# A change to a kernel

A Trainium2 kernel in raw Bass for eight cores. Each change is traced through the code before it is run; then its result is given, and at the end why.

## The inputs

From the reference program:

~~~python
kernel_name = 'mk_decoder_preln_d2_seqx_r8_c76c82'
~~~

The reference program's inputs, by name, type and shape, before any split over the cores:

~~~text
x: float32 [4, 256, 256]
ctx_512: float32 [4, 1601, 64]
L0_attn_W_qkvz: float32 [256, 12288]
L0_attn_W_ba: float32 [256, 64]
L0_attn_conv_w: float32 [8192, 4]
L0_attn_dt_bias: float32 [32]
L0_attn_A_log: float32 [32]
L0_attn_norm_weight: float32 [128]
L0_attn_W_out: float32 [4096, 256]
L0_xattn_Wq: float32 [2048, 256]
L0_xattn_w_kc_q: float32 [16, 128, 192]
L0_xattn_w_kc_kv: float32 [16, 128, 64]
L0_xattn_W_qr: float32 [16, 192, 64]
L0_xattn_W_kr: float32 [16, 64, 64]
L0_xattn_Wo: float32 [256, 2048]
L0_ffn_w_gate: float32 [1024, 256]
L0_ffn_w_up: float32 [1024, 256]
L0_ffn_w_down: float32 [256, 1024]
L1_attn_Wq: float32 [256, 256]
L1_attn_Wk: float32 [64, 256]
L1_attn_Wv: float32 [64, 256]
L1_attn_Wp: float32 [256, 256]
L1_xattn_Wq: float32 [256, 256]
L1_xattn_Wkv_expand: float32 [512, 64]
L1_xattn_Wout: float32 [256, 256]
L1_ffn_gate_weight: float32 [64, 256]
L1_ffn_w_gate: float32 [64, 256, 96]
L1_ffn_w_up: float32 [64, 256, 96]
L1_ffn_w_down: float32 [64, 96, 256]
~~~

## The kernel

This version passes the check below. Parts that the changes do not touch are left out, as marked.

~~~python
from contextlib import ExitStack
import concourse.bass as bass
import concourse.mybir as mybir
F32, BF16 = mybir.dt.float32, mybir.dt.bfloat16
ALU = mybir.AluOpType
ACT = mybir.ActivationFunctionType
AX_X = mybir.AxisListType.X
P = 128
CORES = 8
B, SEQ, D = 4, 256, 256
KD = D // P
C = SEQ // P
OWN = C - 1
HALVES = CORES // B
BANK = 512
NEG = -3.0e38
class Shared:
    def __init__(self, nc, ctx):
        self.nc, self.ctx = nc, ctx
        self.x = self.sb("x", [P, C, D])
        self.xnT = self.sb("xnT", [P, KD, SEQ])
        self.ident = self.sb("ident", [P, 4, P])
        self.neghalf = self.sb("neghalf", [P, 16])
        self.sems = []
        self.bank = ctx.enter_context(nc.psum_tensor("bank", [P, 8, BANK], F32))
    def sb(self, name, shape):
        return self.ctx.enter_context(self.nc.sbuf_tensor(name, shape, F32))
    def sem(self, name):
        self.sems.append(self.nc.alloc_semaphore(name=name))
        return self.sems[-1]
    def end_layer(self):
        self.nc.clear_and_free_semaphores(self.sems)
        self.nc.all_engine_barrier()
        self.sems = []
def start(nc, m, x, ident4, fetch, fetch_small):
    s_load = m.sem("st_load")
    with nc.Block() as block:
        @block.sync
# ... lines 39 to 49 stand in the diff
def layer_norm(nc, m, tag, tiles, fetch=None):
    s_stat, s_mv, s_eps, s_rstd, s_xn, s_tr, s_copied = (
        m.sem(f"{tag}_{n}") for n in ("stat", "mv", "eps", "rstd", "xn", "tr", "copied"))
    n, t0 = len(tiles), tiles[0]
    with ExitStack() as tmp:
        def sb(name, shape):
            return tmp.enter_context(nc.sbuf_tensor(f"{tag}_{name}", shape, F32))
        stat, mv = sb("stats", [P, C, 6]), sb("meanvar", [P, C, 2])
        vare, rstd = sb("vare", [P, C]), sb("rstdv", [P, C])
        xn = sb("xnorm", [P, C, D])
        with nc.Block() as block:
            if fetch is not None:
                @block.sync
                def _(sp):
                    fetch(sp)
            @block.vector
            def _(dve):
                for t in tiles:
                    nc.vector.bn_stats(stat[:, t, :], m.x[:, t, :]).then_inc(s_stat, 1)
                for j, t in enumerate(tiles):
                    dve.wait_ge(s_stat, j + 1)
                    nc.vector.bn_aggr(mv[:, t, :], stat[:, t, :]).then_inc(s_mv, 1)
                dve.wait_ge(s_mv, n)
                nc.vector.tensor_scalar(vare[:, t0:t0 + n], mv[:, t0:t0 + n, 1], 1e-5, None, ALU.add).then_inc(s_eps, 1)
                dve.wait_ge(s_rstd, 1)
                for t in tiles:
# ... lines 76 to 98 left out
HK, GR, HW = 16, 2, P
HV = HK * GR
TAPS = 4
J = 4
ROUNDS = HK // J
NT = J * C
QKV = (2 + GR) * HW
ZW = GR * HW
POOL = {"w": KD * J * QKV, "raw": (2 + GR) * J * (TAPS - 1 + SEQ), "ct0": (2 + GR) * J * SEQ, "z0": NT * GR * HW,
        "wz": KD * J * ZW}
class Pool:
    def __init__(self, m):
        self.t = m.sb("pool", [P, sum(POOL.values())])
    def part(self, name):
        names = list(POOL)
        at = sum(POOL[n] for n in names[:names.index(name)])
        return self.t[:, at:at + POOL[name]]
class DeltaGates:
    ROWS = ROUNDS * GR * C * J
    def __init__(self, nc, m, ctx, d, gates):
        self.nc, self.m, self.d, self.gates = nc, m, d, gates
        self.s = {n: m.sem(f"dg_{n}") for n in (
            "in ba t beta abs rl ex u den ln e0 num dd rd n2 lp sp ea g al cum eg out lay turned p0 r1 p1 r2").split()}
        def sb(name, shape, dt=F32):
            return ctx.enter_context(nc.sbuf_tensor(f"dg_{name}", shape, dt))
        self.w = sb("w", [P, KD, 2 * HV])
        self.dt, self.alog, self.ea = sb("dt", [P, HV]), sb("alog", [P, HV]), sb("ea", [P, HV])
        self.upper = sb("upper", [P, P])
        (self.t, self.beta, self.ab, self.rl, self.ex, self.u, self.den, self.ln, self.e0, self.sp, self.g, self.al,
         self.eg) = (sb(n, [P, C, HV]) for n in "t beta ab rl ex u den ln e0 sp g al eg".split())
        self.lay = sb("lay", [P, ROUNDS, C, GR, J])
        self.parts = sb("parts", [self.ROWS, 3, P], BF16)
        self.rest = sb("rest", [self.ROWS, 2, P])
# ... lines 132 to 143 stand in the diff
        for n in range(C):
            for k in range(KD):
                last = nc.tensor.matmul(m.bank[:, 0, 2 * HV * n:2 * HV * n + 2 * HV], m.xnT[:, k, P * n:P * n + P],
                                        self.w[:, k, :], start=(k == 0), stop=(k == KD - 1))
        last.then_inc(self.s["ba"], 1)
    def tensor_sums(self, pe):
        pe.wait_ge(self.s["g"], 1)
        self.nc.tensor.matmul(self.m.bank[:, 7, 0:C * HV], self.upper[:], self.g[:].rearrange("p t h -> p (t h)"),
                              start=True, stop=True).then_inc(self.s["cum"], 1)
    def tensor_rows(self, pe):
        pe.wait_ge(self.s["lay"], C + 1)
        self.nc.tensor.transpose(self.turned, self.lay[:].rearrange("p e c r j -> p (e c r j)"),
                                 self.m.ident[:, 0, :]).then_inc(self.s["turned"], 1)
    def vector(self, dve):
        v, s = self.nc.vector, self.s
        t, ab, ex, u, den, e0, ln = self.t, self.ab, self.ex, self.u, self.den, self.e0, self.ln
        dve.wait_ge(s["in"], 64)
        dve.wait_ge(s["beta"], 1)
        v.tensor_tensor(t[:], self.ba[:, :, 1, :], self.dt[:].unsqueeze(1).to_broadcast([P, C, HV]), ALU.add).then_inc(s["t"], 1)
        dve.wait_ge(s["t"], 1)
        v.scalar_tensor_tensor(out=ab[:], in0=t[:], scalar=-1.0, in1=t[:], op0=ALU.mult, op1=ALU.max).then_inc(s["abs"], 1)
        v.tensor_scalar(self.rl[:], t[:], 0.0, None, ALU.max).then_inc(s["rl"], 1)
        dve.wait_ge(s["ex"], 1)
        v.tensor_scalar(u[:], ex[:], 1.0, None, ALU.add).then_inc(s["u"], 1)
        dve.wait_ge(s["u"], 1)
        v.tensor_scalar(den[:], u[:], 1.0, None, ALU.subtract).then_inc(s["den"], 1)
# ... lines 170 to 184 left out
        v.tensor_tensor(self.sp[:], ln[:], self.rl[:], ALU.add).then_inc(s["sp"], 1)
# ... lines 186 to 200 left out
        for q, a in enumerate((self.beta, self.eg)):
            for c in range(C):
                v.tensor_copy(self.gates[:, :, q, c::C, :],
                              a[:, c, :].rearrange("p (e j r) -> p e j r", j=J, r=GR)).then_inc(s["out"], 1)
    def scalar(self, act):
        a, s = self.nc.scalar, self.s
        act.wait_ge(s["ba"], 1)
        a.activation(self.beta[:], self.ba[:, :, 0, :], ACT.Sigmoid).then_inc(s["beta"], 1)
        act.wait_ge(s["in"], 64)
        a.activation(self.ea[:], self.alog[:], ACT.Exp).then_inc(s["ea"], 1)
        act.wait_ge(s["abs"], 1)
        a.activation(self.ex[:], self.ab[:], ACT.Exp, scale=-1.0).then_inc(s["ex"], 1)
        act.wait_ge(s["u"], 1)
        a.activation(self.ln[:], self.u[:], ACT.Ln).then_inc(s["ln"], 1)
        act.wait_ge(s["g"], 1)
        a.activation(self.al[:], self.g[:], ACT.Exp, scale=-1.0).then_inc(s["al"], 1)
        act.wait_ge(s["cum"], 1)
        a.activation(self.eg[:], self.cum, ACT.Exp, scale=-1.0).then_inc(s["eg"], 1)
        act.wait_ge(s["turned"], 1)
        a.activation(self.parts[:, 0], self.turned, ACT.Copy).then_inc(s["p0"], 1)
class Count:
    def __init__(self, sem, names):
        self.sem, self.n = sem, len(names)
        self.index = {name: k for k, name in enumerate(names)}
        assert len(self.index) == self.n
    def credit(self):
        return 2 * self.n
    def after(self, e, name):
# ... lines 229 to 248 stand in the diff
    PR = GR * J // 2
    BLOCKS = [(r, t) for r in range(2) for t in range(2)]
    CH = range(2 + GR)
    NCH = len(CH)
    FRONT = [("kk", c) for c in range(C)] + [("qk", c) for c in range(C)] + [("k",)]
    def two(*name):
        return [name + (c, bank) for c in range(C) for bank in range(2)]
    PJ = [("p", ch, hf) for ch in CH for hf in range(2)]
    FRONT += [("v", g) for g in range(4)] + [("n", c) for c in range(C)] + PJ[:2] + [("pad", 0)] + PJ[2:4]
    FILL = dict(zip(range(1, TOP), PJ[4:] + [("z", 0)]))
    LEVEL_JOBS = two("y", 0)
    for l in range(1, TOP):
        LEVEL_JOBS += two("t1", l) + two("x", l) + [FILL[l], ("pad", l)] + two("y", l)
    LEVEL_JOBS += [("t1", TOP, c) for c in range(C)] + two("x", TOP)
    TAIL = [(n, h) for n in ("u0", "s", "o0", "ks", "qs") for h in range(GR)] + [("z", 1), ("u1", 0), ("u1", 1), ("z", 2)]
    TAIL += [("o1", 0), ("o1", 1), ("sr",)] + [("xt", 0, h) for h in range(GR)] + [("z", 3), ("ss",), ("out", 0), ("out", 1)]
    TAIL += [("a", g) for g in range(2)]
    TAIL += [("xt", 1, h) for h in range(GR)] + [("a", g) for g in range(2, 4)] + [("out", 2), ("out", 3)]
    ZJ = [("z", q) for q in range(4)]
    SUMS = [("sr",), ("ss",)] + [("a", g) for g in range(4)]
    PROJ = PJ + ZJ + SUMS
    RING = FRONT + LEVEL_JOBS + TAIL
    RING += [("pad", TOP + n) for n in range(-len(RING) % 8)]
    assert len(RING) % 8 == 0
    FOLD_A = dict(enumerate([PJ[0], PJ[2]] + [FILL[l] for l in range(1, TOP)] + [("z", 1)]))
    FOLD_B = dict(enumerate([PJ[3]] + [("pad", l) for l in range(1, TOP)] + [("z", 2), ("sr",), ("z", 3)], 1))
    assert list(FOLD_A) == list(range(fold.PAIRS)) and list(FOLD_B) == list(range(1, fold.STEPS))
    FOLD_READ = {job: (fold.read_a, i + 1) for i, job in FOLD_A.items()}
    FOLD_READ.update((job, (fold.read_b, i)) for i, job in FOLD_B.items())
    EARLY = 2
    V_PROJ = [("conv", ch, i, j) for ch in CH for i in range(1, TAPS) for j in range(J)]
    A_PROJ = [("raw", ch, hf) for ch in CH for hf in range(2)]
# ... lines 281 to 283 left out
    V = [n for c in range(C) for n in [("n", h, c) for h in range(GR)] + [("w0", c)]]
    V += [("a", h, c) for c in range(C) for h in range(GR)]
    V += [("x0", c) for c in range(C)] + [("kd", h) for h in range(GR)] + [("v", g) for g in range(4)]
    V_AHEAD = ["ss"] + [("e", g) for g in range(4)]
    for l in range(1, TOP):
        V += [("t1", l, c) for c in range(C)] + [("x", l, c) for c in range(C)]
    V += [("t1", TOP, c) for c in range(C)] + ["yd"]
    V += [("u0", h) for h in range(GR)] + [("o0", h) for h in range(GR)] + [("ks", h) for h in range(GR)]
    V += [("qs", h) for h in range(GR)] + [(n, 0, h) for h in range(GR) for n in ("r2", "ms")]
    V += [("u1", h) for h in range(GR)] + [("o1", h) for h in range(GR)]
    V += [(n, 1, h) for h in range(GR) for n in ("r2", "ms")] + [("x+", q) for q in range(4)]
    A = [("y", l, c) for l in range(TOP) for c in range(C)]
    A.insert(A.index(("y", 4, 0)), "zs")
    A += ["yd"]
    A += [("y", TOP, c) for c in range(C)] + [("s", h) for h in range(GR)]
    A += [(n, c, h) for c in range(C) for n in ("sq", "xt") for h in range(GR)]
    G_AHEAD = ["r", "nk", "rq", "r2", "c2"] + [("ec", g) for g in range(4)]
    G = ["xi"] + [("r", h) for h in range(GR)]
    G += [(n, 0, h) for h in range(GR) for n in ("rp", "xn")]
    G += [("xg", h) for h in range(GR)] + [(n, 1, h) for h in range(GR) for n in ("rp", "xn")]
    MAT = [j for j in RING if j not in PROJ and j[0] != "pad"]
    pj, vj, aj = (Count(m.sem(f"dn_proj_{n}"), s) for n, s in (("pe", PJ + ZJ), ("dve", V_PROJ), ("act", A_PROJ)))
    qj = Count(m.sem("dn_sums_pe"), SUMS)
    pm, vm, am, gm = (Count(m.sem(f"dn_mat_{n}"), s) for n, s in (("pe", MAT), ("dve", V), ("act", A), ("pool", G)))
    zj = Count(m.sem("dn_gate_act"), ZJ)
    gh = Count(m.sem("dn_ahead_act"), AHEAD)
# ... lines 310 to 317 stand in the diff
        if n == "k":
            return vm, ("kd", 1)
        if n in ("kk", "qk"):
            return vm, ("n" if n == "kk" else "a", GR - 1, job[1])
        if n == "n":
            return vm, ("x0", job[1])
        if n in ("t1", "x") and job[1] < TOP:
            return vm, job[:3]
        if job[:2] == ("y", TOP - 1):
            return (am if job[2] == 0 else vm), "yd"
        if n == "y":
            return am, job[:3]
        if job[:2] == ("x", TOP):
            return am, ("y", TOP, job[2])
        if n in ("s", "xt"):
            return am, job
        if n == "out":
            return vm, ("x+", job[1])
        return vm, job
    FIRST = dict(zip(PJ + ZJ, [1, 2, 3, 4, 5, 6, 7, 0, 1, 2, 3, 4]))
    def bank_of(job):
        return RING.index(job) % 8
    def bank_in(e, job):
        return FIRST[job] if first(e) else bank_of(job)
    fold.bank_a = {i: bank_of(job) for i, job in FOLD_A.items()}
    fold.bank_b = {i: bank_of(job) for i, job in FOLD_B.items()}
    def rounds(eng, front, project, rest, gates_ahead):
        project(0, 0)
        gates_ahead(0, 0)
        for e in range(ROUNDS):
            front(e, e % 2)
            if not last_round(e):
                project(e + 1, 1 - e % 2)
            rest(e, e % 2)
    def first(e):
        return e == 0
    def last_round(e):
        return e == ROUNDS - 1
# ... lines 356 to 369 stand in the diff
        ct = [pool.part("ct0").rearrange("p (c j t) -> p c j t", c=NCH, j=J), sb("ct1", [P, NCH, J, SEQ])]
        z = [pool.part("z0").rearrange("p (t r n) -> p t r n", t=NT, r=GR), sb("z1", [P, NT, GR, HW])]
        xg = sb("xg", [P, GR, NT, HW])
        ssv, rr, = sb("ssv", [P, 2, NT]), sb("rr", [P, 2, NT])
        nk, rq, r2 = sb("nk", [P, NT]), sb("rq", [P, NT]), sb("r2", [P, NT])
        c2 = sb("c2", [P, NT, GR])
        E = sb("E", [P, 4, 4, P])
        sq = raw[:, 0:2, :, TAPS - 1:]
        Ec = sb("Ec", [P, 4, 4, P])
        sqx = Ec
        halves = Ec[:].rearrange("p g j n -> p (g j n)").rearrange("p (b c r m n) -> p b c r m n", b=2, c=C, r=2, m=PR)
        T1, Y = halves[:, 0], halves[:, 1]
        MT = sb("MT", [P, 4, 4, P])
        xn = MT
        AT = sb("AT", [P, 4, 4, P])
        xT = sb("xT", [P, 4, 4, P])
        flat = xT[:].rearrange("p g j n -> p (g j n)")
        X = flat[:, 0:1024].rearrange("p (c m t n) -> p c m t n", c=C, m=PR, t=2)
        T6 = flat[:, 1024:1536].rearrange("p (c m n) -> p c m n", c=C, m=PR)
        Yf = sb("Y", [P, C, PR, 2, P])
        vp = sb("vp", [P, GR, NT, HW])
        kd = sb("kd", [P, GR, J, HW])
        U = sb("U", [P, GR, J, HW])
        S = sb("S", [HW, GR, J, HW])
        R = sb("R", [P, GR, J, HW])
        srow = R[:, 0].rearrange("p j n -> p (j n)")
        ks = sb("ks", [P, GR, J, HW])
        os_ = ks
        qs = sb("qs", [P, GR, J, HW])
        ssx, rx = sb("ssx", [P, GR, C, J]), sb("rx", [P, GR, C, J])
        def four(bank):
            return m.bank[:, bank, :].rearrange("p (j n) -> p j n", j=J)
        def cols(a):
            return a.unsqueeze(2).to_broadcast([P, 4, P])
        N64 = P // 2
        def half(n):
            return slice(N64 * n, N64 * n + N64)
        def pair(bank):
            return m.bank[:, bank:bank + 2, 0:PR * N64].rearrange("p b (m n) -> p b m n", m=PR)
        def full(c, h, j):
            return Yf[:, c, (J * h + j) // 2, j % 2, :]
# ... lines 411 to 422 stand in the diff
                        sp.wait_ge(pj.sem, pj.after(e - 1, ZJ[-1]))
                        sp.dma_start(wz, d["dn_wz"][e]).then_inc(s_wz, 16)
                    sp.wait_ge(qj.sem, qj.after(e - 1, ("a", 3)))
                    for n in range(3):
                        sp.dma_start(rows[n:n + 1, :], first_gates.parts[4 * J * e:4 * J * e + 4 * J, n, :]).then_inc(s_rows, 16)
                    if not last_round(e):
                        sp.wait_ge(pj.sem, pj.after(e, PJ[-1]))
                        sp.dma_start(w, d["dn_w"][e + 1]).then_inc(s_w, 16)
                    else:
                        sp.wait_ge(pj.sem, pj.after(e, PJ[-1]))
                        for i in range(2):
                            fold.load(sp, i)
                        sp.wait_ge(vj.sem, vj.after(e, LAST_CONV))
                        sp.wait_ge(qj.sem, qj.after(e, ("sr",)))
                        for i in range(2, fold.SLOTS):
                            fold.load(sp, i)
                    sp.wait_ge(pm.sem, pm.after(e - 1, ("out", 3)))
                    sp.dma_start(wo[:], d["dn_wo"][e]).then_inc(s_wo, 16)
                for i in range(fold.SLOTS, fold.PAIRS):
                    sp.wait_ge(fold.s_b, i - 2)
                    fold.load(sp, i)
            @block.tensor
            def _(pe):
                pe.sem_inc(pj.sem, pj.credit())
                pe.sem_inc(qj.sem, qj.credit())
                pe.sem_inc(pm.sem, pm.credit())
                first_gates.tensor_logits(pe)
                def take(job, e, now):
                    n = RING.index(job)
                    if first(e) and job in PROJ:
# ... lines 453 to 456 left out
                    while (RING[k] not in FOLD_READ if last_round(r) and RING[k] in PROJ else
                           RING[k][0] == "pad" and not (last_round(r) and RING[k] in FOLD_READ)):
# ... lines 459 to 478 left out
                def gate_job(e, s, job):
                    if first(e):
# ... lines 481 to 484 left out
                    pe.wait_ge(s_wz, e * 16 + 16)
                    bank = take(job, e, e - 1)
                    for c in range(C):
                        for k in range(KD):
                            last = nc.tensor.matmul(m.bank[:, bank, ZW * c:ZW * c + ZW],
                                                    m.xnT[:, k, P * c:P * c + P], wz[:, k, job[1], :],
                                                    start=(k == 0), stop=(k == KD - 1))
                    last.then_inc(pj.sem, 1)
                def gates_ahead(e, s):
# ... lines 494 to 496 left out
                    pe.wait_ge(s_pad, 3)
                    sum_rows(e)
                    sum_columns(e)
                    for g in range(4):
                        decay_rows(e, g)
                def decay_rows(e, g):
                    bank = take(("a", g), e, e - 1)
                    if first(e):
                        for had in [n for n in SUMS[:2 + g] if bank_of(n) == bank]:
                            if had == ("sr",):
                                pe.wait_ge(gh.sem, gh.after(0, had))
                            else:
                                pe.wait_ge(vh.sem, vh.after(0, "ss" if had == ("ss",) else ("e", had[1])))
                    pe.wait_ge(s_rows, 48 * (e + 1))
                    nc.tensor.matmul(m.bank[:, bank, :], ones3[:], rows[:, J * P * g:J * P * g + J * P],
                                     start=True, stop=True).then_inc(qj.sem, 1)
                def sum_rows(e):
                    bank = take(("sr",), e, e - 1)
                    pe.wait_ge(gh.sem, gh.after(e, ("sq", 1)))
                    for i in range(4):
                        last = nc.tensor.matmul(m.bank[32 * i:32 * i + 32, bank, :], ones[:],
                                                sq[:, i // 2, 2 * (i % 2):2 * (i % 2) + 2, :], start=True, stop=True)
                    last.then_inc(qj.sem, 1)
                def sum_columns(e):
                    bank = take(("ss",), e, e - 1)
                    pe.wait_ge(gh.sem, gh.after(e, ("sr",)))
                    for i in range(4):
# ... lines 524 to 533 stand in the diff
                            for had in [p for p in PJ[:n] if FIRST[p] == bank]:
                                pe.wait_ge(aj.sem, aj.after(0, ("raw",) + had[1:]))
                            if bank == 7:
                                pe.wait_ge(first_gates.s["eg"], 1)
                            if bank == 0:
                                pe.wait_ge(first_gates.s["r1"], 1)
                        _, ch, hf = job
                        for a in range(2):
                            for k in range(KD):
                                last = nc.tensor.matmul(m.bank[:, bank, SEQ * a:SEQ * a + SEQ],
                                                        w[:, k, 2 * hf + a, HW * ch:HW * ch + HW], m.xnT[:, k, :],
                                                        start=(k == 0), stop=(k == KD - 1))
                        last.then_inc(pj.sem, 1)
                def front(e, s):
                    q, k = ct[s][:, 0], ct[s][:, 1]
                    pe.wait_ge(sj.sem, sj.after(e, ("silu", 1)))
                    for c in range(C):
                        bank = take(("kk", c), e, e)
                        for j in range(J):
                            last = nc.tensor.matmul(m.bank[:, bank, P * j:P * j + P], k[:, j, P * c:P * c + P],
                                                    k[:, j, P * c:P * c + P], start=True, stop=True)
                        last.then_inc(pm.sem, 1)
                    for c in range(C):
                        bank = take(("qk", c), e, e)
                        for j in range(J):
                            last = nc.tensor.matmul(m.bank[:, bank, P * j:P * j + P], k[:, j, P * c:P * c + P],
# ... lines 560 to 572 left out
                    for c in range(C):
                        bank = take(("n", c), e, e)
                        pe.wait_ge(vm.sem, vm.after(e, ("w0", c)))
                        nc.tensor.matmul(m.bank[:, bank, 0:2 * PR * 32], swap[:], w0[:, c].rearrange("p m n -> p (m n)"),
# ... lines 577 to 582 left out
                def folded(i):
                    e = ROUNDS - 1
                    if i in FOLD_A:
                        fold.first_products(pe, i, take(FOLD_A[i], e, e))
                    if i in FOLD_B:
                        fold.second_products(pe, i, take(FOLD_B[i], e, e))
                def rest(e, s):
# ... lines 590 to 706 left out
                    pe.wait_ge(s_wo, e * 16 + 16)
# ... lines 708 to 733 left out
                rounds(pe, front, lambda e, s: project(e, PJ if first(e) else []), rest, gates_ahead)
            @block.scalar
            def _(act):
# ... lines 737 to 742 left out
                act.wait_ge(s_pad, 1)
                first_gates.scalar(act)
# ... lines 745 to 757 left out
                def silu(e, s, ch):
                    act.wait_ge(vj.sem, vj.after(e, ("conv", ch, TAPS - 1, J - 1)))
# ... lines 760 to 767 left out
                def raw_copy(e, ch, hf):
                    act.wait_ge(vj.sem, vj.after(e - 1, ("conv", ch, TAPS - 1, J - 1)))
                    act.wait_ge(pj.sem, pj.after(e, ("p", ch, hf)))
                    nc.scalar.activation(raw[:, ch, 2 * hf:2 * hf + 2, TAPS - 1:],
                                         m.bank[:, bank_in(e, ("p", ch, hf)), :].rearrange("p (j t) -> p j t", j=2),
                                         ACT.Copy).then_inc(aj.sem, 1)
                def first_tap(e, s, ch):
                    if ch == 0:
                        act.wait_ge(s_cw[s], (e - s) * 8 + 16)
                        act.wait_ge(pm.sem, pm.after(e - 2, ("qs", GR - 1)))
                    act.wait_ge(aj.sem, aj.after(e, ("raw", ch, 1)))
                    for j in range(J):
                        last = nc.scalar.activation(ct[s][:, ch, j], raw[:, ch, j, 0:SEQ], ACT.Copy,
                                                    scale=cw[s][:, j, ch, 0:1])
                    last.then_inc(tj.sem, 1)
                def project(e, s):
                    for ch in CH if first(e) else CH[:EARLY]:
# ... lines 785 to 789 left out
                def rest(e, s):
# ... lines 791 to 796 left out
                    act.wait_ge(s_pad, 4)
# ... lines 798 to 805 left out
                    if not more:
                        act.wait_ge(pj.sem, pj.after(e, ZJ[-1]))
                        for i in range(2):
                            fold.copy_first(act, i)
                    for l in range(TOP):
                        if not more and l:
                            fold.copy_first(act, l + 1)
# ... lines 813 to 817 left out
                        for c in range(C):
                            src = pair_of(("y", l, c))
                            if l < TOP - 1:
                                nc.scalar.activation(Y[:, c], src, ACT.Copy).then_inc(am.sem, 1)
                            else:
                                nc.scalar.activation(Y[:, c, 1], src[:, 1], ACT.Copy).then_inc(am.sem, 1)
# ... lines 824 to 833 left out
                    src = pair_of(("y", TOP - 1, 0))
                    for r, t in BLOCKS:
                        last = nc.scalar.activation(Yf[half(r), 0, :, t, half(r)], src[half(t), r], ACT.Copy)
                    last.then_inc(am.sem, 1)
                    for c in range(C):
                        src = pair_of(("x", TOP, c))
                        nc.scalar.activation(Yf[half(0), c, :, :, half(1)].rearrange("p m t n -> p t m n"), src[half(0)],
# ... lines 841 to 855 left out
                    def turned(c):
                        for h in range(GR):
                            nc.scalar.activation(xT[:, 2 * h + c], bank(("xt", c, h)), ACT.Copy,
                                                 scale=nw[:, 0:1]).then_inc(am.sem, 1)
# ... lines 860 to 863 left out
                    else:
                        fold.copy_first(act, TOP + 1)
# ... lines 866 to 877 left out
            def _(pool):
                t = nc.gpsimd
                t.memset(raw[:, :, :, 0:TAPS - 1], 0.0).then_inc(s_pad, 1)
                t.memset(ones[:], 1.0).then_inc(s_pad, 1)
                pool.wait_ge(s_pad, 2)
                t.memset(ones3[:], 1.0).then_inc(s_pad, 1)
                pool.wait_ge(s_pad, 3)
                t.memset(Yf[half(1), :, :, :, half(0)], 0.0).then_inc(s_pad, 1)
                pool.wait_ge(s_pad, 4)
                pool.sem_inc(gm.sem, gm.credit())
                pool.sem_inc(ph.sem, ph.credit())
                pool.wait_ge(s_cst, 48)
                def scaled_decays(e):
                    beta = gates[:, e, 0]
# ... lines 892 to 896 left out
                    t.tensor_scalar(rq[:], rr[:, 0], float(HW) ** -0.5, None, ALU.mult).then_inc(ph.sem, 1)
# ... lines 898 to 908 left out
                    x = X.rearrange("p c m t n -> p (c m t) n")
                    t.tensor_copy(x, eye.unsqueeze(1).to_broadcast([P, 2 * C * PR, N64])).then_inc(gm.sem, 1)
                def rest(e, s):
                    for h in range(GR):
                        pool.wait_ge(vm.sem, vm.after(e, ("ks", h)))
                        t.tensor_tensor(R[:, h], vp[:, h, 1::C, :], ks[:, h], ALU.subtract).then_inc(gm.sem, 1)
                    def rms(c, h):
                        pool.wait_ge(vm.sem, vm.after(e, ("ms", c, h)))
                        t.tensor_tensor(rx[:, h, c], ssx[:, h, c], m.neghalf[:, 0:4], ALU.pow).then_inc(gm.sem, 1)
                        pool.wait_ge(gm.sem, gm.after(e, ("rp", c, h)))
                        t.tensor_tensor(xn[:, 2 * h + c], xg[:, h, c::C, :], cols(rx[:, h, c]), ALU.mult).then_inc(gm.sem, 1)
                    for h in range(GR):
                        rms(0, h)
                    for h in range(GR):
                        pool.wait_ge(vm.sem, vm.after(e, ("o1", h)))
                        pool.wait_ge(am.sem, am.after(e, "zs"))
                        t.tensor_tensor(xg[:, h, 1::C, :], os_[:, h], z[s][:, 1::C, h, :], ALU.mult).then_inc(gm.sem, 1)
                    for h in range(GR):
                        rms(1, h)
                    if not last_round(e):
                        scaled_decays(e + 1)
                rounds(pool, front, lambda e, s: None, rest, lambda e, s: scaled_decays(e))
            @block.vector
            def _(dve):
                t = nc.vector
# ... lines 934 to 940 stand in the diff
                    if i == 1:
                        dve.wait_ge(tj.sem, tj.after(e, ("tap", ch)))
                    for j in heads:
                        if i > 1:
                            dve.wait_ge(vj.sem, vj.after(e, ("conv", ch, i - 1, j)))
                        t.scalar_tensor_tensor(out=ct[s][:, ch, j], in0=raw[:, ch, j, i:i + SEQ],
                                               scalar=cw[s][:, j, ch, i:i + 1], in1=ct[s][:, ch, j],
                                               op0=ALU.mult, op1=ALU.add).then_inc(vj.sem, 1)
                def half_taps(e, s, numbers):
                    for n in numbers:
                        tap(e, s, n // 6, 1 + n % 6 // 2, (2 * (n % 2), 2 * (n % 2) + 1))
                def project(e, s):
                    dve.wait_ge(s_cw[s], (e - s) * 8 + 16)
                    if first(e):
                        half_taps(e, s, range(24))
                def source(e, name):
# ... lines 957 to 962 stand in the diff
                        src = bank(("kk", c))
                        for h in range(GR):
                            dve.wait_ge(ph.sem, ph.after(e, ("ec", SG.index((h, c)))))
                            t.tensor_tensor(MT[:, GR * c + h], src, Ec[:, 2 * h + c], ALU.mult).then_inc(vm.sem, 1)
                        dve.wait_ge(vm.sem, vm.after(e, ("n", GR - 1, c)))
                        for r in range(2):
                            last = t.tensor_tensor(w0[half(r), c], MT[half(r), GR * c:GR * c + GR].rearrange("p g j n -> p (g j) n")
                                                   [:, :, N64 * r + 1:N64 * r + N64:2],
                                                   masks[half(r), 0, 0:32].unsqueeze(1).to_broadcast([N64, 2 * PR, 32]),
                                                   ALU.mult)
                        last.then_inc(vm.sem, 1)
                    for c in range(C):
                        triangle(c)
                    for c in range(C):
                        src = bank(("qk", c))
                        for h in range(GR):
                            t.tensor_tensor(AT[:, 2 * h + c], src, E[:, 2 * h + c], ALU.mult).then_inc(vm.sem, 1)
                    dve.wait_ge(gm.sem, gm.after(e, "xi"))
                    for c in range(C):
                        dve.wait_ge(pm.sem, pm.after(e, ("n", c)))
                        x = X[:, c].rearrange("p m t n -> p (m t) n")[:, :, 0::2]
                        src = m.bank[:, bank_of(("n", c)), 0:2 * PR * 32].rearrange("p (m n) -> p m n", n=32)
                        t.tensor_tensor(x, x, src, ALU.subtract).then_inc(vm.sem, 1)
                    src = bank(("k",))
                    for h in range(GR):
                        t.tensor_tensor(kd[:, h], src, E[:, 2 * h, :, P - 1:P].to_broadcast([P, 4, P]),
# ... lines 989 to 997 left out
                def decays(e, numbers):
                    dve.wait_ge(ph.sem, ph.after(e - 1, ("ec", 3)))
                    for g in numbers:
                        h, c = SG[g]
                        dve.wait_ge(qj.sem, qj.after(e, ("a", g)))
                        src = m.bank[:, bank_of(("a", g)), :]
                        t.tensor_tensor_scan(E[:, 2 * h + c].rearrange("p j n -> p (j n)"), src,
# ... lines 1005 to 1009 left out
                def rest(e, s):
                    eg = gates[:, e, 1]
                    def bank(name):
                        return source(e, name)
                    def ahead(*numbers, folded=()):
                        if not last_round(e):
                            half_taps(e + 1, 1 - s, numbers)
                        else:
                            for i in folded:
                                fold.copy_second(dve, i)
                    if last_round(e):
                        dve.wait_ge(pm.sem, pm.after(e - 1, ("qs", GR - 1)))
                        fold.copy_second(dve, 1)
# ... lines 1023 to 1025 left out
                    for l in range(1, TOP):
                        for c in range(C):
                            t.tensor_tensor(T1[:, c], pair_of(("t1", l, c)),
                                            masks[:, l, :].unsqueeze(1).unsqueeze(1).to_broadcast([P, 2, PR, N64]),
# ... lines 1030 to 1041 left out
                    src = pair_of(("y", TOP - 1, 1))
                    for r, b in BLOCKS:
                        last = t.tensor_copy(Yf[half(r), 1, :, b, half(r)], src[half(b), r])
# ... lines 1045 to 1057 left out
                    def mean_square(c, h):
                        t.tensor_reduce(ssx[:, h, c], sqx[:, 2 * h + c], AX_X, ALU.add).then_inc(vm.sem, 1)
                        dve.wait_ge(vm.sem, vm.after(e, ("r2", c, h)))
                        t.tensor_scalar(ssx[:, h, c], ssx[:, h, c], 1.0 / HW, 1e-6, ALU.mult, ALU.add).then_inc(vm.sem, 1)
# ... lines 1062 to 1085 left out
L, LR, CQ, KW = 64, 64, 192, P
# ... lines 1087 to 1090 left out
class LatentFold:
    PAIRS, STEPS, SLOTS = PAIRS, PAIRS + 2, 4
    def __init__(self, nc, m, d, pool):
        self.nc, self.m, self.d = nc, m, d
        self.wfold = pool.part("ct0").rearrange("p (i k h a n) -> p i k h a n", i=PAIRS, k=KD, h=2, a=2)
        self.wouts = pool.part("wz").rearrange("p (i n) -> p i n", i=PAIRS)
# ... lines 1097 to 1104 left out
        self.s_w = [m.sem(f"fold_w{n}") for n in range(self.SLOTS)]
# ... lines 1106 to 1111 left out
    def load(self, eng, i):
        n = i % self.SLOTS
        eng.dma_start(self.low[n][self.rows(i)], self.d["mla_low"][i]).then_inc(self.s_w[n], 16)
        eng.dma_start(self.tall[n], self.d["mla_tall"][i]).then_inc(self.s_w[n], 16)
    def first_products(self, pe, i, bank):
        nc, m = self.nc, self.m
        pe.wait_ge(self.s_w[i % self.SLOTS], i // self.SLOTS * 32 + 32)
# ... lines 1119 to 1156 left out
    def copy_second(self, dve, i):
# ... lines 1158 to 1162 left out
        if i >= 2:
            src = bank[:, n, 2 * L:2 * L + KD * 2 * L].rearrange("p (k h n) -> p k h n", k=KD, h=2)
            for a in range(2):
                last = t.tensor_copy(self.wfold[:, i - 2, :, :, a, :], src)
        last.then_inc(self.read_b, 1)
def latent_attention(nc, m, tag, d, pool, fold, fetch_later):
# ... lines 1169 to 1187 left out
    with ExitStack() as tmp:
        def sb(name, shape, dt=F32):
            return tmp.enter_context(nc.sbuf_tensor(f"mla_{name}", shape, dt))
# ... lines 1191 to 1193 left out
        wfold, wouts = fold.wfold, fold.wouts
# ... lines 1195 to 1199 left out
        def fetch(sp):
            for dst, src in ((key, "ctxT"), (cosT, "cosT"), (sw, "swT"), (sinT, "sinT")):
                for rows, at in halves:
                    sp.dma_start(dst[rows], d["mla_" + src][:, at:at + HALF]).then_inc(s_kin, 16)
        layer_norm(nc, m, tag, range(C), fetch)
# ... lines 1205 to 1257 left out
        assert 2 * LT * PER * P <= sum(POOL.values()) - POOL["wz"]
# ... lines 1259 to 1397 left out
class MlpWeights:
# ... lines 1399 to 1403 left out
    def load(self, eng):
        for dst, src in ((self.gate, "f0_gate"), (self.up, "f0_up"), (self.down, "f0_down")):
            eng.dma_start(dst[:], self.d[src]).then_inc(self.loaded, 16)
# ... lines 1407 to 1459 left out
G, GH, HD = 4, 4, 16
WIDE_HD = 32
class AttentionWeights:
    def __init__(self, nc, ctx, tag, d, names):
        self.names = {n: d[f"{tag}_{n}"] for n in names.split()}
        self.held = {n: ctx.enter_context(nc.sbuf_tensor(f"{tag}_{n}", list(src.shape), F32))
                     for n, src in self.names.items()}
        self.loaded = nc.alloc_semaphore(name=f"{tag}_loaded")
    def load(self, eng):
        for n, src in self.names.items():
            eng.dma_start(self.held[n][:], src).then_inc(self.loaded, 16)
# ... lines 1471 to 1495 left out
def causal_attention(nc, m, norm, tag, weights, mask, mask_loaded, context, keys_of):
# ... lines 1497 to 1507 left out
    with ExitStack() as tmp:
        def sb(name, shape):
            return tmp.enter_context(nc.sbuf_tensor(f"{tag}_{name}", shape, F32))
# ... lines 1511 to 1523 left out
        def score(g):
            first = GH if g == 1 else 0
            at = SEQ if g == 3 else 0
            return m.bank[:, first:first + GH, at:at + SEQ]
# ... lines 1528 to 1696 left out
EXPERTS, TOP, EW = 64, 8, 96
# ... lines 1698 to 1728 left out
def experts(nc, m, norm, w, out, s_out):
    s_gu, s_sg, s_wg, s_h, s_ht, s_htc, s_y, s_x = (
        m.sem(f"moe_{n}") for n in ("gu", "sg", "wg", "h", "ht", "htc", "y", "x"))
    s_lg, s_cp, s_mx, s_rep, s_sel, s_sub, s_exp, s_em, s_sum, s_rec, s_w = (
        m.sem(f"rt_{n}") for n in ("lg", "cp", "mx", "rep", "sel", "sub", "exp", "em", "sum", "rec", "w"))
    layer_norm(nc, m, norm, [OWN])
    with ExitStack() as tmp:
        def sb(name, shape):
            return tmp.enter_context(nc.sbuf_tensor(f"moe_{name}", shape, F32))
# ... lines 1738 to 1746 left out
        with nc.Block() as block:
# ... lines 1748 to 1810 left out
            def _(pool):
                pool.wait_ge(s_w, 1)
# ... lines 1813 to 1820 left out
            def _(dve):
# ... lines 1822 to 1838 left out
                nc.vector.tensor_scalar(weight[:], em[:], rec[:], None, ALU.mult).then_inc(s_w, 1)
# ... lines 1840 to 1847 left out
def program(nc, d, out):
    with ExitStack() as ctx:
# ... lines 1850 to 1852 left out
        fold = LatentFold(nc, m, d, pool)
        delta_attention(nc, m, "ln1", d, pool, fold)
        m.end_layer()
        with ExitStack() as late:
# ... lines 1857 to 1869 left out
            latent_attention(nc, m, "ln2", d, pool, fold, fetch_later)
# ... lines 1871 to 1883 left out
def kernel(**inputs):
# ... lines 1885 to 1889 left out
    arrays = {"ident4": np.tile(np.eye(P, dtype=np.float32), (1, 4))}
# ... lines 1891 to 1898 left out
    def heads32(w, swap):
        w = w.reshape(G, GH, HD, -1)
        if swap:
# ... lines 1902 to 1934 left out
    w = inputs["L0_attn_W_qkvz"].reshape(KD, P, ROUNDS, J, QKV + ZW).transpose(2, 1, 0, 3, 4)
    arrays["dn_w"], arrays["dn_wz"] = w[..., :QKV], w[..., QKV:]
    wba = inputs["L0_attn_W_ba"].reshape(D, HK, 2, GR).transpose(0, 2, 1, 3).reshape(D, 2 * HV)
    arrays["dn_wba"] = tiles(wba)
    arrays["dn_dt"], arrays["dn_alog"] = inputs["L0_attn_dt_bias"], inputs["L0_attn_A_log"]
    cw = inputs["L0_attn_conv_w"].reshape(-1, HW, TAPS)
    cw = np.concatenate([cw[:HK, None], cw[HK:2 * HK, None], cw[2 * HK:].reshape(HK, GR, HW, TAPS)], 1)
    arrays["dn_cw"] = cw.reshape(ROUNDS, J, 2 + GR, HW, TAPS).transpose(0, 3, 1, 2, 4)
    arrays["dn_wo"] = inputs["L0_attn_W_out"].reshape(ROUNDS, J, GR, HW, D).transpose(0, 3, 1, 2, 4)
    arrays["dn_nw"] = inputs["L0_attn_norm_weight"].reshape(HW, 1)
    arrays["dn_upper"] = np.triu(np.ones((P, P), np.float32))
    row, col = np.arange(P)[:, None], np.arange(P)[None, :]
    row, col = row % (P // 2), col[:, :P // 2]
    masks = [((row >> l) != (col >> l)) & ((row >> (l + 1)) == (col >> (l + 1))) & (row > col) for l in range(6)]
    masks[0] = (row % 2 == 0) & (row // 2 == col)
    arrays["dn_masks"] = np.stack(masks + [row == col], 1).astype(np.float32)
# ... lines 1951 to 1978 left out
~~~

## The check

Each version is built for the chip and then run in the instruction-level simulator with its race detector on. The run must end, and the outputs must be finite and agree with the reference within bounds. A version can fail by a data race, a semaphore race, a deadlock, NaN or inf, wrong values, a read of memory that it has not written, or a refusal by the build. The simulator fills memory that was never written with NaN and refuses most reads of bytes that still belong to an earlier tile. The race detector takes semaphore waits and drains, with what follows from them, as order. Queue order serves between TensorE's matmuls and transposes, except in the row-tile case below; on another engine it does not order a compute instruction's write after an earlier compute instruction's read, whatever the distance. It also counts as data races, when nothing orders them, two engines on one PSUM bank and 32-partition quadrant, reads included; two matmuls from different row tiles of one tiling mode into one bank and quadrant; and two Pool instructions in which different Q7 cores both read or both write the same 16 partitions, the cores being counted from each operand's start partition. A wait on an engine's compute instruction covers its earlier compute instructions. Most reads of SBUF or PSUM bytes last written under another tensor's name are refused, padding included.

## Change 1, to the kernel above

~~~diff
--- before.py
+++ after.py
@@ -39,11 +39,11 @@
         def _(sp):
             sp.dma_start(m.x[:], x.rearrange("(c p) d -> p c d", p=P)).then_inc(s_load, 16)
             fetch(sp)
-            sp.wait_ge(s_load, 32)
         @block.scalar
         def _(act):
             act.dma_start(m.ident[:], ident4.rearrange("p (n q) -> p n q", n=4)).then_inc(s_load, 16)
             fetch_small(act)
+            act.wait_ge(s_load, 32)
         @block.vector
         def _(dve):
             nc.vector.memset(m.neghalf[:], -0.5)
@@ -132,12 +132,14 @@
         self.ba = m.bank[:, 0, 0:C * 2 * HV].rearrange("p (t q h) -> p t q h", t=C, q=2)
         self.cum = m.bank[:, 7, 0:C * HV].rearrange("p (t h) -> p t h", t=C)
         self.turned = m.bank[0:self.ROWS, 0, 0:P]
-    def fetch(self, sp):
+    def fetch_logits(self, sp):
         s_in, d = self.s["in"], self.d
         sp.dma_start(self.w[:], d["dn_wba"]).then_inc(s_in, 16)
         sp.dma_start(self.dt[:], d["dn_dt"].partition_broadcast(P)).then_inc(s_in, 16)
-        sp.dma_start(self.alog[:], d["dn_alog"].partition_broadcast(P)).then_inc(s_in, 16)
-        sp.dma_start(self.upper[:], d["dn_upper"]).then_inc(s_in, 16)
+    def fetch_sums(self, act):
+        s_in, d = self.s["in"], self.d
+        act.dma_start(self.upper[:], d["dn_upper"]).then_inc(s_in, 16)
+        act.dma_start(self.alog[:], d["dn_alog"].partition_broadcast(P)).then_inc(s_in, 16)
     def tensor_logits(self, pe):
         nc, m = self.nc, self.m
         pe.wait_ge(self.s["in"], 64)
@@ -229,20 +231,29 @@
         return e * self.n + self.index[name] + 1 + 2 * self.n
 def delta_attention(nc, m, norm, d, pool, fold):
     s_w, s_wz = m.sem("dn_w"), m.sem("dn_wz")
+    s_wqk, s_cst, s_cw = m.sem("dn_w_qk"), m.sem("dn_cst"), [m.sem(f"dn_cw{s}") for s in range(2)]
     with ExitStack() as tmp:
         def sb(name, shape):
             return tmp.enter_context(nc.sbuf_tensor(f"dn_{name}", shape, F32))
+        nw, masks, swap = sb("nw", [HW, 1]), sb("masks", [P, 7, P // 2]), sb("swap", [P, P])
+        cw = [sb(f"cw{s}", [P, J, 2 + GR, TAPS]) for s in range(2)]
         gates = sb("gates", [P, ROUNDS, 2, NT, GR])
         w = pool.part("w").rearrange("p (k j n) -> p k j n", k=KD, j=J)
         wz = pool.part("wz").rearrange("p (k j n) -> p k j n", k=KD, j=J)
         first_gates = DeltaGates(nc, m, tmp, d, gates)
-        start(nc, m, d["x"], d["ident4"], lambda sp: sp.dma_start(w, d["dn_w"][0]).then_inc(s_w, 16),
-              first_gates.fetch)
+        def fetch_weights(sp):
+            first_gates.fetch_logits(sp)
+            sp.dma_start(w[:, :, :, 0:2 * HW], d["dn_w"][0, :, :, :, 0:2 * HW]).then_inc(s_wqk, 16)
+            sp.dma_start(cw[0][:], d["dn_cw"][0]).then_inc(s_cw[0], 16)
+            sp.dma_start(w[:, :, :, 2 * HW:QKV], d["dn_w"][0, :, :, :, 2 * HW:QKV]).then_inc(s_w, 16)
+        start(nc, m, d["x"], d["ident4"], fetch_weights, first_gates.fetch_sums)
         def fetch(sp):
+            for dst, src in ((masks, "masks"), (swap, "swap"), (nw, "nw")):
+                sp.dma_start(dst[:], d["dn_" + src]).then_inc(s_cst, 16)
             sp.dma_start(wz, d["dn_wz"][0]).then_inc(s_wz, 16)
         layer_norm(nc, m, norm, range(C), fetch)
-        delta_rounds(nc, m, d, gates, first_gates, w, wz, s_w, s_wz, pool, fold)
-def delta_rounds(nc, m, d, gates, first_gates, w, wz, s_w, s_wz, pool, fold):
+        delta_rounds(nc, m, d, gates, first_gates, w, wz, cw, (nw, masks, swap), s_w, s_wqk, s_wz, s_cw, s_cst, pool, fold)
+def delta_rounds(nc, m, d, gates, first_gates, w, wz, cw, constants, s_w, s_wqk, s_wz, s_cw, s_cst, pool, fold):
     GS = [(h, c) for h in range(GR) for c in range(C)]
     SG = [(h, c) for c in range(C) for h in range(GR)]
     TOP = 6
@@ -310,8 +321,8 @@
     vh, ph = Count(m.sem("dn_ahead_dve"), V_AHEAD), Count(m.sem("dn_ahead_pool"), G_AHEAD)
     sj, tj = Count(m.sem("dn_silu_act"), SILU), Count(m.sem("dn_tap_act"), TAP)
     s_rows = m.sem("dn_rows_loaded")
-    s_cst, s_pad = (m.sem(f"dn_{n}") for n in ("cst", "pad"))
-    s_cw, s_wo = [m.sem(f"dn_cw{s}") for s in range(2)], m.sem("dn_wo")
+    s_pad, s_wo = m.sem("dn_pad"), m.sem("dn_wo")
+    nw, masks, swap = constants
     LAST_CONV = V_PROJ[-1]
     def reader(job):
         n = job[0]
@@ -356,14 +367,10 @@
     with ExitStack() as tmp:
         def sb(name, shape):
             return tmp.enter_context(nc.sbuf_tensor(f"dn_{name}", shape, F32))
-        cw = [sb(f"cw{s}", [P, J, NCH, TAPS]) for s in range(2)]
         wo = sb("wo", [HW, J, GR, D])
-        nw = sb("nw", [HW, 1])
         ones = sb("ones", [P, 32])
         rows = tmp.enter_context(nc.sbuf_tensor("dn_rows", [3, 4 * J * P], BF16))
         ones3 = tmp.enter_context(nc.sbuf_tensor("dn_ones3", [3, P], BF16))
-        masks = sb("masks", [P, TOP + 1, P // 2])
-        swap = sb("swap", [P, P])
         w0 = sb("w0", [P, C, PR * 2, P // 4])
         eye = masks[:, TOP, :]
         raw = pool.part("raw").rearrange("p (c j t) -> p c j t", c=NCH, j=J)
@@ -411,12 +418,11 @@
         with nc.Block() as block:
             @block.sync
             def _(sp):
-                for dst, src in ((masks, "masks"), (nw, "nw"), (swap, "swap")):
-                    sp.dma_start(dst[:], d["dn_" + src]).then_inc(s_cst, 16)
                 for e in range(ROUNDS):
                     s = e % 2
-                    sp.wait_ge(vj.sem, vj.after(e - 2, LAST_CONV))
-                    sp.dma_start(cw[s][:], d["dn_cw"][e]).then_inc(s_cw[s], 16)
+                    if not first(e):
+                        sp.wait_ge(vj.sem, vj.after(e - 2, LAST_CONV))
+                        sp.dma_start(cw[s][:], d["dn_cw"][e]).then_inc(s_cw[s], 16)
                     if first(e):
                         sp.wait_ge(first_gates.s["r2"], 1)
                     else:
@@ -524,10 +530,12 @@
                         last = nc.tensor.transpose(m.bank[:, bank, P * i:P * i + P], srow[:, P * i:P * i + P], m.ident[:, 0, :])
                     last.then_inc(qj.sem, 1)
                 def project(e, jobs):
-                    pe.wait_ge(s_w, e * 16 + 16)
+                    if not first(e):
+                        pe.wait_ge(s_w, e * 16 + 16)
                     for n, job in ((PJ.index(p), p) for p in jobs):
                         bank = take(job, e, e - 1)
                         if first(e):
+                            pe.wait_ge(s_wqk if job[1] < 2 else s_w, 16)
                             if n == 3:
                                 first_gates.tensor_sums(pe)
                                 first_gates.tensor_rows(pe)
@@ -934,7 +942,6 @@
                 dve.sem_inc(vj.sem, vj.credit())
                 dve.sem_inc(vm.sem, vm.credit())
                 dve.sem_inc(vh.sem, vh.credit())
-                dve.wait_ge(s_cst, 48)
                 dve.wait_ge(s_pad, 1)
                 first_gates.vector(dve)
                 def tap(e, s, ch, i, heads):
@@ -957,6 +964,8 @@
                     dve.wait_ge(pm.sem, pm.after(e, name))
                     return four(bank_of(name))
                 def front(e, s):
+                    if first(e):
+                        dve.wait_ge(s_cst, 48)
                     def bank(name):
                         return source(e, name)
                     def triangle(c):
~~~

### Trace

1. Hunks in order.
 - `start`: the `s_load` wait of 32 moves from sync to scalar.
 - `DeltaGates.fetch` splits into `fetch_logits` (w, dt) and `fetch_sums` (upper, alog), all on `s_in`.
 - `delta_attention`: new `s_wqk`; `s_cst`, `s_cw`, `nw`, `masks`, `swap`, `cw` move outward; the round-0 `w` load splits into columns 0:256 and 256:512 with `cw[0]` between; the constants are fetched during `layer_norm`.
 - `delta_rounds`: new signature, `nw, masks, swap = constants`, local allocations and semaphores removed.
 - Sync block: constant loads removed; `cw` load skipped for e = 0.
 - PE `project`: in round 0 a wait per job on `s_wqk` or `s_w`.
 - DVE: the `s_cst` wait moves from the block's top into `front`, first round only.

2. `s_load`. Sync issues `m.x` (+16), scalar issues `m.ident` (+16). Scalar then runs `act.wait_ge(s_load, 32)`. Could 32 be met with one transfer incomplete? The total of all increments is 32, so both must be complete; the Trainium skill's DMA page warns that only the full count means landed data, and this is the full count. The DMAs stand before the wait in their queues, so nothing blocks. The readers in `layer_norm` start after the block ends; scalar now brings to the end of that block what sync brought before. The mechanics of the block end are not printed, and it treats the two engines through the same `nc.Block()`. No engine reads `m.x` inside the start block: the vector body begins with a memset of `neghalf`.

3. `s_in`. Four transfers: w and dt on sync, upper and alog on scalar, 4 x 16 = 64. Who calls them? `fetch_weights(sp)` begins with `first_gates.fetch_logits(sp)`; `start` receives `first_gates.fetch_sums` as `fetch_small` and calls `fetch_small(act)`. Both halves are called once. Waiters: `tensor_logits` 64, `vector` 64, `scalar` 64 before alog. `upper` is read by PE in `tensor_sums`, after the 64 in `tensor_logits`. No intermediate value is waited on, so the order in which two queues finish does not matter.

4. Does the split of `w` name the right columns? `w` is [128, 2, 4, 512], since QKV = 4 x 128. The halves are 0:256 and 256:512, with no gap. A job `("p", ch, hf)` reads `w[:, k, 2 * hf + a, HW * ch:HW * ch + HW]`: ch 0 reads 0:128, ch 1 128:256, ch 2 256:384, ch 3 384:512. The wait is `s_wqk if job[1] < 2 else s_w`, 16; `job[1]` is ch. Each job waits for its own half. Source `d["dn_w"][0, :, :, :, 0:2 * HW]` has shape [128, 2, 4, 256], equal to the destination; the inner run is 1 KiB of contiguous elements and the k and j steps (2048, 512) join into one dimension of 8 on both sides. Dim 0 remains the partition step. The transfer is legal.

5. `s_w` in later rounds. Round 0 still gives 16 (the second half only). Round 1 loads the whole `w` with +16 after `pj.after(0, PJ[-1])`, giving 32; `project(1, ...)` waits 1 * 16 + 16 = 32. Round 3 waits 64 after four loads. The count agrees. Can the reload collide with the first `s_wqk` transfer or its readers? Job 0 waited for `s_wqk`, job 4 for `s_w`, and PJ[-1] is the last job, whose completion covers the earlier ones on PE. Reads and both writes precede the reload. The `s_w` wait of 16 is passed before the second increment can be issued, so no other increment can meet it.

6. Does the removed leading wait in `project(0)` leave a deadlock? The added waits come before `tensor_sums` at n == 3, but both weight transfers are issued in `start` with no wait in front of them. They finish unconditionally.

7. `cw`. Waits are `(e - s) * 8 + 16`: e=0, s=0: 16; e=1, s=1: 16; e=2, s=0: 32; e=3, s=1: 32. Increments: `s_cw[0]` 16 from start, then +16 at e=2; `s_cw[1]` 16 at e=1, +16 at e=3. Match. At e=1 the guard is `vj.after(-1, LAST_CONV)` = 2n, which equals the credit `dve.sem_inc(vj.sem, vj.credit())` alone, and `cw[1]` has no earlier user. At e=2 it waits for round 0's last conv; DVE passed `s_cw[0]` >= 16 before that, and each first conv of a channel waits on `tj` for scalar's tap. Old readers and the first write are ordered before the overwrite. Dropping the e=0 wait removes one that credit already satisfied.

8. `s_cst`: three DMAs in `fetch`, 48. The order is now masks, swap, nw; only the total is waited on. Which readers lose cover because DVE's wait moved? The calls before DVE's first `front` are `first_gates.vector`, `project(0, 0)` and `gates_ahead(0, 0)`. The first two read gate tensors, `raw`, `cw` and `ct`. In `gates_ahead`, the `decays` scan's remaining operands are in left-out lines 1005-1009; the operand it must match is 512 wide, while `masks` is [128, 7, 64], so nothing printed puts `masks` there. The first printed use is `masks[half(r), 0, 0:32]` in `triangle`, inside `front`, after the new wait at its top. Later rounds follow in program order.

9. Other engines on those constants. Pool keeps `pool.wait_ge(s_cst, 48)` before `eye`. PE reads `swap` in the `("n", c)` job after `vm.after(e, ("w0", c))`, which DVE raises after its `s_cst` wait, so the order carries over. Scalar reads `nw` in `turned`, on PE's `xt` output; the preceding wait is in left-out lines, but that product depends on `xn`, which Pool writes after its own `s_cst` wait. Covered through the chain.

10. Names and space. The inner `dn_cw`, `dn_nw`, `dn_masks`, `dn_swap` allocations are gone, so no name is doubled. 2 + GR = 4 = NCH, and 7 = TOP + 1 with the local TOP of 6. The peak in `delta_rounds` holds the same tensors as before; `layer_norm` holds more, about 2.8 KiB beside a 2 KiB `xnorm`. These bytes are not shared with `layer_norm` temporaries, as their scope encloses it, so transfers in flight across it land in their own bytes. One semaphore is added; 256 exist and the printed names for this layer do not approach that.

11. Which tensors now take over `layer_norm`'s freed bytes? `wo` comes first, 8192 bytes against about 2.1 KiB of temporaries. It is written by a DMA in the rounds block, after the norm's block has ended, and PE waits `s_wo` `e * 16 + 16` before reading. That reuse closes.

12. Weighing: no wait lost its producer, every count agrees, and shapes match. The riskiest new access is PE reading the first `w` half under its own semaphore; `pe.wait_ge(s_wqk if job[1] < 2 else s_w, 16)` closes it. Next is `masks` on DVE, closed by the `s_cst` wait in `front`. The residue is unseen lines that might use constants before `front`. The forecast is that the version passes.

Verdict before the run: it passes the check (chance of passing: 91 in 100).

### Result

The version passed the check. It also gave the right result on a Trainium2 chip.

## Why change 1 passed

A near version failed with a semaphore race:

~~~text
SemaphoreRace: PE (I-216) waits for semaphore $109 dn_w >= 16, which can be met by SP (I-55) (incremented it to 16) and also by SP (I-57) (incremented it to 32): on hardware the wait may pass after either.
~~~

From that version to this one:

~~~diff
--- before.py
+++ after.py
@@ -232,5 +232,5 @@
 def delta_attention(nc, m, norm, d, pool, fold):
     s_w, s_wz = m.sem("dn_w"), m.sem("dn_wz")
-    s_cst, s_cw = m.sem("dn_cst"), [m.sem(f"dn_cw{s}") for s in range(2)]
+    s_wqk, s_cst, s_cw = m.sem("dn_w_qk"), m.sem("dn_cst"), [m.sem(f"dn_cw{s}") for s in range(2)]
     with ExitStack() as tmp:
         def sb(name, shape):
@@ -244,5 +244,5 @@
         def fetch_weights(sp):
             first_gates.fetch_logits(sp)
-            sp.dma_start(w[:, :, :, 0:2 * HW], d["dn_w"][0, :, :, :, 0:2 * HW]).then_inc(s_w, 16)
+            sp.dma_start(w[:, :, :, 0:2 * HW], d["dn_w"][0, :, :, :, 0:2 * HW]).then_inc(s_wqk, 16)
             sp.dma_start(cw[0][:], d["dn_cw"][0]).then_inc(s_cw[0], 16)
             sp.dma_start(w[:, :, :, 2 * HW:QKV], d["dn_w"][0, :, :, :, 2 * HW:QKV]).then_inc(s_w, 16)
@@ -253,6 +253,6 @@
             sp.dma_start(wz, d["dn_wz"][0]).then_inc(s_wz, 16)
         layer_norm(nc, m, norm, range(C), fetch)
-        delta_rounds(nc, m, d, gates, first_gates, w, wz, cw, (nw, masks, swap), s_w, s_wz, s_cw, s_cst, pool, fold)
-def delta_rounds(nc, m, d, gates, first_gates, w, wz, cw, constants, s_w, s_wz, s_cw, s_cst, pool, fold):
+        delta_rounds(nc, m, d, gates, first_gates, w, wz, cw, (nw, masks, swap), s_w, s_wqk, s_wz, s_cw, s_cst, pool, fold)
+def delta_rounds(nc, m, d, gates, first_gates, w, wz, cw, constants, s_w, s_wqk, s_wz, s_cw, s_cst, pool, fold):
     GS = [(h, c) for h in range(GR) for c in range(C)]
     SG = [(h, c) for c in range(C) for h in range(GR)]
@@ -532,9 +532,9 @@
                 def project(e, jobs):
                     if not first(e):
-                        pe.wait_ge(s_w, e * 16 + 32)
+                        pe.wait_ge(s_w, e * 16 + 16)
                     for n, job in ((PJ.index(p), p) for p in jobs):
                         bank = take(job, e, e - 1)
                         if first(e):
-                            pe.wait_ge(s_w, 16 if job[1] < 2 else 32)
+                            pe.wait_ge(s_wqk if job[1] < 2 else s_w, 16)
                             if n == 3:
                                 first_gates.tensor_sums(pe)
~~~

The riskiest place is round 0, where two loads fill the halves of `w` and are in flight together: nothing in `fetch_weights` waits between `w[:, :, :, 0:2 * HW]` and `w[:, :, :, 2 * HW:QKV]`.

In the near version both added 16 to `s_w`, and PE waited for 16 for channels 0 and 1. The message names that pair: PE I-216 waits for `dn_w >= 16`, which SP I-55 or SP I-57 can meet. The rule is in the message, and the DMA page states the hazard: DMAs do not finish in issue order, and the increments of two in flight on one semaphore can mix, so it asks for one semaphore per in-flight slot. Reaching 16 therefore did not show that the first half had landed.

Here the first half adds to `s_wqk`, and `pe.wait_ge(s_wqk if job[1] < 2 else s_w, 16)` waits on the semaphore of the half that the job reads. Each then has one round-0 increment. The next increment of `s_w` follows `sp.wait_ge(pj.sem, pj.after(e, PJ[-1]))`, so PE has passed its 16 by then. Round e waits for `e * 16 + 16`, up to 64 in round 3. The version also gave the right result on a chip; the near version on a chip is not run.

The trace in hindsight. The forecast was right. Steps 4 and 5 decided it: each job waits on its own half's semaphore, and no second increment of `s_w` can come before the wait of 16 is passed. Recounted: halves 0:256 and 256:512, `s_w` 16 to 64, `s_cw` 16, 16, 32, 32, `s_cst` 48, `s_in` 64, `wo` 8192 bytes.

Step 2 rested on the unprinted end of a block, step 8 on the left-out operands of the scan in `decays`, and step 9 on left-out waits in scalar's `rest`. The pass settles these for the simulator's check: no race or unwritten read was found on `masks`, `swap` or `nw`.

To carry over. When one load is split into several DMAs in flight together and the consumer waits part-way, check that each part has its own semaphore, and recount the later waits on the semaphore that the reloads keep using.
